# A change to a kernel

A Trainium2 kernel in raw Bass. Each change is traced through the code before it is run; then its result is given, and at the end why.

## The inputs

From the reference program:

~~~python
kernel_name = 'mk_seq_preln_d1_jaxref_r4_ae8c2d'
_drawn_inputs = setup_inputs
def setup_inputs(seed: int=0):
    np.random.seed(seed)
    _w = jnp.asarray
    def _L0_attn_setup():
        import jax, jax.numpy as jnp
        import numpy as np
        B, N, DIM, H = (2, 512, 256, 16)
        DH = DIM // H
        SCALE = DH ** (-0.5)
        def _rotary_emb(n, d, dtype):
            inv_freq = 1.0 / 10000.0 ** (jnp.arange(0, d, 2, dtype=jnp.float32) / d)
            freqs = jnp.outer(jnp.arange(n, dtype=jnp.float32), inv_freq)
            return jnp.concatenate([freqs, freqs], axis=-1).astype(dtype)
        def _rotate_half(x):
            x1, x2 = jnp.split(x, 2, axis=-1)
            return jnp.concatenate([-x2, x1], axis=-1)
        def _apply_rotary(freqs, t):
            return t * jnp.cos(freqs) + _rotate_half(t) * jnp.sin(freqs)
        key = jax.random.key(seed)
        ks = jax.random.split(key, 4)
        x = jax.random.normal(ks[0], (B, N, DIM), dtype=jnp.float32)
        Wq = jax.random.normal(ks[1], (DIM, DIM), dtype=jnp.float32) * DIM ** (-0.5)
        Wkv = jax.random.normal(ks[2], (DIM, DIM), dtype=jnp.float32) * DIM ** (-0.5)
        Wout = jax.random.normal(ks[3], (DIM, DIM), dtype=jnp.float32) * DIM ** (-0.5)
        bout = jnp.zeros((DIM,), dtype=jnp.float32)
        return {'x': x, 'Wq': Wq, 'Wkv': Wkv, 'Wout': Wout, 'bout': bout}
    _L0_attn_in = _L0_attn_setup()
    def _L0_ffn_setup():
        import jax, jax.numpy as jnp
        import numpy as np
        B, S, D = (4, 1024, 256)
        DD = 4 * D
        N_EXPERTS = 8
        CAPACITY = 1.0
        LN_EPS = 1e-05
        key = jax.random.key(seed)
        ks = jax.random.split(key, 8)
        s1 = 1.0 / np.sqrt(D)
        s2 = 1.0 / np.sqrt(DD)
        return {'x': jax.random.normal(ks[0], (B, S, D), jnp.float32), 'gate_w': jax.random.normal(ks[1], (N_EXPERTS, D), jnp.float32) * 0.02, 'ln_w': jnp.ones((D,), jnp.float32), 'ln_b': jnp.zeros((D,), jnp.float32), 'fc1s': jax.random.normal(ks[2], (N_EXPERTS, DD, D), jnp.float32) * s1, 'b1s': jax.random.normal(ks[3], (N_EXPERTS, DD), jnp.float32) * s1, 'fc2s': jax.random.normal(ks[4], (N_EXPERTS, D, DD), jnp.float32) * s2, 'b2s': jax.random.normal(ks[5], (N_EXPERTS, D), jnp.float32) * s2}
    _L0_ffn_in = _L0_ffn_setup()
    _d = {'L0_attn_x': _L0_attn_in['x'], 'L0_attn_Wq': _L0_attn_in['Wq'], 'L0_attn_Wkv': _L0_attn_in['Wkv'], 'L0_attn_Wout': _L0_attn_in['Wout'], 'L0_attn_bout': _L0_attn_in['bout'], 'L0_ffn_gate_w': _L0_ffn_in['gate_w'], 'L0_ffn_ln_w': _L0_ffn_in['ln_w'], 'L0_ffn_ln_b': _L0_ffn_in['ln_b'], 'L0_ffn_fc1s': _L0_ffn_in['fc1s'], 'L0_ffn_b1s': _L0_ffn_in['b1s'], 'L0_ffn_fc2s': _L0_ffn_in['fc2s'], 'L0_ffn_b2s': _L0_ffn_in['b2s']}
    _x0 = _d['L0_attn_x']
    _d['L0_attn_x'] = jax.random.normal(jax.random.fold_in(jax.random.key(seed), 1), (8, 1024, 256), dtype=_x0.dtype)
    del _x0
    return _d
def setup_inputs(seed=0):
    import zlib
    import numpy as np
    out = dict(_drawn_inputs(seed))
    spreads = {'L0_attn_bout': (0.0, 0.1), 'L0_ffn_ln_w': (1.0, 0.6), 'L0_ffn_ln_b': (0.0, 0.8)}
    factors = {'L0_ffn_b1s': 8.0, 'L0_ffn_b2s': 8.0}
    for name, (base, spread) in spreads.items():
        noise = np.random.default_rng([zlib.crc32(name.encode()), seed]).standard_normal(out[name].shape)
        drawn = base * np.exp(spread * noise) if base else spread * noise
        out[name] = jnp.asarray(drawn.astype(out[name].dtype))
    for name, factor in factors.items():
        out[name] = (out[name] * factor).astype(out[name].dtype)
    return out
~~~

## The kernel

This version passes the check below. Parts that the changes do not touch are left out, as marked.

~~~python
from contextlib import ExitStack
import numpy as np
import concourse.bass as bass
from concourse import mybir
F32 = mybir.dt.float32
BF16 = mybir.dt.bfloat16
I32 = mybir.dt.int32
U32 = mybir.dt.uint32
F32R = mybir.dt.float32r
ALU = mybir.AluOpType
ACT = mybir.ActivationFunctionType
AX = mybir.AxisListType
P = 128
B, N, D = 8, 1024, 256
H, DH = 16, 16
TILES = N // P
TOK = B * N
DC = D // P
HALF = DH // 2
PAIRS = H // 2
NP = B * PAIRS
PARTS = 3
EPS = 1e-5
E, FF = 8, 1024
K = TOK // E
FC = FF // P
ROW = D + E
class Alloc:
    def __init__(self, nc, ctx):
        self.nc, self.ctx = nc, ctx
    def sb(self, name, shape, dt=F32):
        return self.ctx.enter_context(self.nc.sbuf_tensor(name, shape, dt))
    def ps(self, name, shape, dt=F32):
        return self.ctx.enter_context(self.nc.psum_tensor(name, shape, dt))
    def sem(self, name):
        return self.ctx.enter_context(self.nc.semaphore(name))
def past(count, least=1):
    return not isinstance(count, int) or count >= least
class Flow:
    def __init__(self, step, passes):
        self.step, self.passes = step, passes
    def at(self, it, j, lag):
        turn = it if j >= lag else it - 1
        k = (j - lag) % self.step
        if isinstance(turn, int) and not 0 <= turn < self.passes:
            return None
        return turn, k, turn * self.step + k
    def run(self, eng, body, last_lag):
        for j in range(self.step):
            body(0, j)
        with eng.Fori(1, self.passes) as it:
            for j in range(self.step):
                body(it, j)
        for j in range(last_lag):
            body(self.passes, j)
def project(nc, x, w_qkv, rot_cos, rot_sin, ident_d, parts_dram, v_dram):
    SEQS = 2
    STEP = SEQS * TILES
    PASSES = B // SEQS
    GROUP = 4
    GROUPS = STEP // GROUP
    NORM, PROJ, TURN, BACK, CUT, LAST = 6, 7, 8, 10, 11, 12
    with ExitStack() as ctx:
# ... lines 64 to 116 left out
            def load(it, g):
                if past(it):
                    sp.wait_ge(xn_done, it * STEP + ((g + 1) * GROUP - STEP))
                sp.dma_start(xb[:, g * GROUP:(g + 1) * GROUP],
                             x_v[bass.ds(it * GROUPS + g, 1)].rearrange("o p i d -> p (o i) d")).then_inc(x_in[g], 16)
            def store(it, s):
                done = it * STEP + (s + 1) * TILES
                sp.wait_ge(part1_done, done)
                sp.wait_ge(part2_done, done)
                sp.wait_ge(part3_done, done)
                for c in range(4):
                    kind, chunk = c // 2, c % 2
                    for part in range(PARTS):
                        sp.dma_start(
                            parts_dram[bass.ds((it * SEQS + s) * H + chunk * 8, 8), kind, part],
                            parts[:, s, c, part]).then_inc(parts_out[s], 16)
                sp.wait_ge(values_done, done)
                sp.dma_start(v_dram[bass.ds(it * SEQS + s, 1)].rearrange("o r p n -> p (o r) n"),
                             values[:, s].rearrange("p r i h e -> p r (i h e)")).then_inc(v_out[s], 16)
            def body(it):
                load(it + 1, 0)
                if past(it):
                    store(it - 1, 1)
                load(it + 1, 1)
                load(it + 1, 2)
                store(it, 0)
                load(it + 1, 3)
# ... lines 144 to 160 left out
        def _(dve):
# ... lines 162 to 171 left out
            def normalise(it, k, n):
                dve.wait_ge(rstd_done, it * GROUPS + (k // GROUP + 1))
                if past(n, 2):
                    dve.wait_ge(xT_done, n - 1)
                nc.vector.tensor_scalar(xn[:, k % 2], xb[:, k], mv[:, k, 0:1], rstd[:, k:k + 1],
                                        ALU.subtract, ALU.mult).then_inc(xn_done, 1)
            def cos_product(it, k, n):
                i = k % TILES
                dve.wait_ge(qkv_done, n + 1)
                if past(n, 2):
                    dve.wait_ge(rot_done, n - 1)
                nc.vector.tensor_tensor(t_cos[:, k % 2].rearrange("p (h d) -> p h d", d=DH),
                                        qkv[:, k % 2].rearrange("p (h d) -> p h d", d=DH),
                                        cosb[:, i:i + 1, :].to_broadcast([P, 2 * H, DH]),
                                        ALU.mult).then_inc(cos_done, 1)
            def rest_of(it, k, n):
                s, i = k // TILES, k % TILES
                dve.wait_ge(part1_done, n + 1)
                if past(n, 2):
                    dve.wait_ge(part3_done, n - 1)
                nc.vector.tensor_tensor(rest[:, k % 2], ps_rT[:, k % 2], parts[:, s, :, 0, i * P:(i + 1) * P],
                                        ALU.subtract).then_inc(rest_done, 1)
            def third_part(it, k, n):
                s, i = k // TILES, k % TILES
                cols = slice(i * P, (i + 1) * P)
                dve.wait_ge(part2_done, n + 1)
                nc.vector.tensor_tensor(parts[:, s, :, 2, cols], rest[:, k % 2], parts[:, s, :, 1, cols],
                                        ALU.subtract).then_inc(part3_done, 1)
            def body(it, j):
                for stage, lag in ((statistics, 0), (normalise, NORM), (cos_product, TURN), (rest_of, CUT),
                                   (third_part, LAST)):
                    tile = flow.at(it, j, lag)
                    if tile:
                        stage(*tile)
# ... lines 206 to 208 left out
            flow.run(dve, body, LAST)
        @block.gpsimd
        def _(pool):
            def inverse_root(it, k, n):
                g = k // GROUP
                cols = slice(g * GROUP, (g + 1) * GROUP)
                pool.wait_ge(mv_done, n + 1)
                nc.gpsimd.tensor_tensor(veps[:, cols], mv[:, cols, 1], epsb[:], ALU.add).then_inc(veps_done, 1)
                pool.wait_ge(veps_done, it * GROUPS + (g + 1))
                nc.gpsimd.tensor_tensor(rstd[:, cols], veps[:, cols], mhalf[:], ALU.pow).then_inc(rstd_done, 1)
            def turn(it, k, n):
                i = k % TILES
# ... lines 221 to 225 left out
                for h in range(2):
                    nc.gpsimd.tensor_tensor(
                        ts[:, :, h * HALF:(h + 1) * HALF], src[:, :, (1 - h) * HALF:(2 - h) * HALF],
                        sinb[:, i:i + 1, h * HALF:(h + 1) * HALF].to_broadcast([P, 2 * H, HALF]),
                        ALU.mult).then_inc(sin_done, 1)
                pool.wait_ge(cos_done, n + 1)
                pool.wait_ge(sin_done, n * 2 + 2)
                if past(n, 2):
                    pool.wait_ge(rT_done, n - 1)
                    pool.wait_ge(values_done, n - 1)
                nc.gpsimd.tensor_tensor(rot[:, k % 2], t_cos[:, k % 2], t_sin[:], ALU.add).then_inc(rot_done, 1)
            def body(it, j):
                tile = flow.at(it, j, 0)
                if tile and j % GROUP == GROUP - 1:
                    inverse_root(*tile)
                tile = flow.at(it, j, TURN)
                if tile:
                    turn(*tile)
            pool.wait_ge(consts_in, 64)
            pool.wait_ge(halves_set, 2)
            flow.run(pool, body, TURN)
        @block.scalar
        def _(act):
            def turned_tokens(it, k, n):
                act.wait_ge(xT_done, n + 1)
                if past(n, 2):
                    act.wait_ge(q_done, n - 1)
                nc.scalar.copy(xnT[:, k % 2], ps_xT[:, k % 2, 0:DC]).then_inc(xnT_done, 1)
            def projected(it, k, n):
                act.wait_ge(q_done, n + 1)
                if past(n, 2):
                    act.wait_ge(rot_done, n - 1)
                nc.scalar.copy(qkv[:, k % 2], ps_q[:, k % 2]).then_inc(qkv_done, 1)
            def first_part(it, k, n):
                s, i = k // TILES, k % TILES
                if i == 0 and past(it):
                    act.wait_ge(parts_out[s], 16 * 4 * PARTS * it)
                    act.wait_ge(v_out[s], 16 * it)
                act.wait_ge(rT_done, n + 1)
                nc.scalar.copy(parts[:, s, :, 0, i * P:(i + 1) * P], ps_rT[:, k % 2]).then_inc(part1_done, 1)
                nc.scalar.copy(values[:, s, :, i],
                               rot[:, k % 2, D:2 * D].rearrange("p (r h d) -> p r h d", h=2, d=DH)
                               ).then_inc(values_done, 1)
            def second_part(it, k, n):
                s, i = k // TILES, k % TILES
                act.wait_ge(rest_done, n + 1)
                nc.scalar.copy(parts[:, s, :, 1, i * P:(i + 1) * P], rest[:, k % 2]).then_inc(part2_done, 1)
            def body(it, j):
                for stage, lag in ((turned_tokens, NORM), (projected, PROJ), (first_part, BACK), (second_part, CUT)):
                    tile = flow.at(it, j, lag)
                    if tile:
                        stage(*tile)
            flow.run(act, body, CUT)
        @block.tensor
        def _(pe):
            def turn_tokens(it, k, n):
                pe.wait_ge(xn_done, n + 1)
                if past(n, 2):
                    pe.wait_ge(xnT_done, n - 1)
                for c in range(DC):
                    mm = nc.tensor.transpose(ps_xT[:, k % 2, c], xn[:, k % 2, c * P:(c + 1) * P], ident[:])
                mm.then_inc(xT_done, 1)
            def products(it, k, n):
                pe.wait_ge(xnT_done, n + 1)
                if past(n, 2):
                    pe.wait_ge(qkv_done, n - 1)
                for c in range(DC):
                    mm = nc.tensor.matmul(ps_q[:, k % 2], xnT[:, k % 2, c], w[:, c], start=(c == 0), stop=(c == DC - 1))
                mm.then_inc(q_done, 1)
            def turn_back(it, k, n):
                pe.wait_ge(rot_done, n + 1)
                if past(n, 2):
                    pe.wait_ge(rest_done, n - 1)
                for c in range(4):
                    mm = nc.tensor.transpose(ps_rT[:, k % 2, c], rot[:, k % 2, c * P:(c + 1) * P], ident[:])
                mm.then_inc(rT_done, 1)
            def body(it, j):
                for stage, lag in ((turn_tokens, NORM), (products, PROJ), (turn_back, BACK)):
                    tile = flow.at(it, j, lag)
                    if tile:
                        stage(*tile)
            pe.wait_ge(consts_in, 64)
            flow.run(pe, body, BACK)
SLOTS = ((0, 0), (1, 1), (0, 1), (1, 0), (2, 0), (0, 2))
SLOT_ROW = ([0, 16, 32, 48, 64, 80], [64, 80, 96, 112, 0, 16])
MAX_ROW = (96, 32)
MAX_PARTS = 2
def slot_runs(h, kind):
    runs = []
    for row, of in zip(SLOT_ROW[h], SLOTS):
        part = of[kind]
        if runs and runs[-1][0] + runs[-1][2] * DH == row and runs[-1][1] + runs[-1][2] == part:
            runs[-1][2] += 1
        else:
            runs.append([row, part, 1])
    return runs
CHUNK = 512
HALVES = N // CHUNK
def attend(nc, parts_dram, v_dram, o_dram, ident_d):
    NG = 2 * TILES
    TURN_AT = 12
    with ExitStack() as ctx:
        a = Alloc(nc, ctx)
        identb = a.sb("a_identb", [P, P], BF16)
        identf = a.sb("a_identf", [P, P])
        qb = a.sb("a_q", [P, 3, 2, N], BF16)
        kb = a.sb("a_k", [P, 3, 2, N], BF16)
        v_raw = a.sb("a_v_raw", [P, 3, TILES, 2, DH])
        vb = a.sb("a_v", [P, 3, TILES, 2, 2 * DH])
        prob = a.sb("a_prob", [P, 4, N])
        mx = a.sb("a_mx", [P, TILES, 2, 2])
        nm = a.sb("a_nm", [P, TILES, 2])
        nsplit = a.sb("a_nsplit", [P, 2, MAX_PARTS, TILES], BF16)
        zero = a.sb("a_zero", [P, TILES, 2])
        mrow = a.sb("a_mrow", [2 * MAX_PARTS * TILES, P], BF16)
        oraw = a.sb("a_oraw", [P, CHUNK])
        sm = a.ps("a_sm", [P, 2, 2, CHUNK])
        st = a.ps("a_st", [P, 3, CHUNK])
        pv = a.ps("a_pv", [P, CHUNK])
        set_up = a.sem("a_set_up")
        ident_in = a.sem("a_ident_in")
        identb_set = a.sem("a_identb_set")
        qk_in = [a.sem(f"a_qk_in{i}") for i in range(3)]
        v_in = [a.sem(f"a_v_in{i}") for i in range(3)]
        v_placed = a.sem("a_v_placed")
        m_in = a.sem("a_m_in")
        o_out = a.sem("a_o_out")
        sm_done = a.sem("a_sm_done")
        max_done = a.sem("a_max_done")
        nm_done = a.sem("a_nm_done")
        n1_done = a.sem("a_n1_done")
        n2_done = a.sem("a_n2_done")
        mT_done = a.sem("a_mT_done")
        mrow_done = a.sem("a_mrow_done")
        st_done = a.sem("a_st_done")
        exp_done = a.sem("a_exp_done")
        pv_done = a.sem("a_pv_done")
        evac_done = a.sem("a_evac_done")
        block = ctx.enter_context(nc.Block())
        QK_LOADS = sum(len(slot_runs(h, kind)) for h in range(2) for kind in range(2))
        UNITS = 2 * NG
        AHEAD = NG + NG // 2
        turned = sm[0:2 * MAX_PARTS * TILES, 0, 0, 0:P // 2].bitcast(BF16)
        class Pair:
            def __init__(self, k, c, p=None):
                self.k, self.c, self.p = k, c, p
                self.n = k * 3 + c
                self.buf = c % 3
                self.turn = k + c // 3
            def plus(self, d):
                return Pair(self.k, self.c + d, None if self.p is None else self.p + d)
            def exists(self):
                return self.p is None or self.p < NP
            def first(self):
                return self.p == 0
        def pairs(eng, body):
            body(Pair(0, 0, 0))
            with eng.Fori(0, (NP - 4) // 3) as k:
                for c in range(1, 4):
                    body(Pair(k, c))
            for p in range(NP - 3, NP):
                body(Pair(0, p, p))
        @block.sync
        def _(sp):
            def load(q):
                if not (q.p is not None and q.p < 3):
                    sp.wait_ge(st_done, (q.n - 2) * UNITS)
                for h in range(2):
                    for kind, buf in ((0, qb), (1, kb)):
                        for row, part, parts in slot_runs(h, kind):
                            sp.dma_start(buf[row:row + parts * DH, q.buf, h, :],
                                         parts_dram[bass.ds(q.n * 2 + h, 1), kind, part:part + parts]
                                         .rearrange("o s d n -> (o s d) n")).then_inc(qk_in[q.buf], 16)
                if not (q.p is not None and q.p < 3):
                    sp.wait_ge(v_placed, q.n - 2)
                sp.dma_start(v_raw[:, q.buf].rearrange("p i h e -> p (i h e)"),
                             v_dram[bass.ds(q.n, 1)].rearrange("o p n -> (o p) n")).then_inc(v_in[q.buf], 16)
            def store(q):
                sp.wait_ge(evac_done, q.n + 1)
                sp.dma_start(o_dram[bass.ds(q.n, 1)].rearrange("o h c r n -> (o h c r) n"), oraw[:]).then_inc(o_out, 16)
            def max_rows(q):
                sp.wait_ge(mrow_done, q.n + 1)
                rows = MAX_PARTS * TILES
                for h in range(2):
                    sp.dma_start(qb[MAX_ROW[h]:MAX_ROW[h] + MAX_PARTS, q.buf, h, :].rearrange("r (t c) -> r t c", c=P),
                                 mrow[h * rows:(h + 1) * rows, :]).then_inc(m_in, 16)
            def body(q):
                if not q.first() and q.plus(2).exists():
                    load(q.plus(2))
                if not q.first():
                    store(q.plus(-1))
                if q.plus(1).exists():
                    max_rows(q.plus(1))
            sp.dma_start(identf[:], ident_d).then_inc(ident_in, 16)
            for p in range(3):
                load(Pair(0, p, p))
            sp.wait_ge(set_up, 7)
            max_rows(Pair(0, 0, 0))
            pairs(sp, body)
            store(Pair(0, NP - 1, NP - 1))
            sp.wait_ge(o_out, 16 * NP)
        @block.tensor
        def _(pe):
            def scores(q, g, ic):
                jt, h = g // 2, g % 2
                u = g * 2 + ic
                slot = (q.c * UNITS + u) % 3
                if g == 0 and ic == 0:
                    pe.wait_ge(m_in, (q.n + 1) * 32)
                if not (q.first() and u < 3):
                    pe.wait_ge(exp_done, q.n * UNITS + (u - 2))
                nc.tensor.matmul(st[:, slot], kb[:, q.buf, h, jt * P:(jt + 1) * P],
                                 qb[:, q.buf, h, ic * CHUNK:(ic + 1) * CHUNK],
                                 start=True, stop=True).then_inc(st_done, 1)
            def values(q, jt):
                if jt == 0:
                    pe.wait_ge(v_placed, q.n + 1)
                    if not q.first():
                        pe.wait_ge(evac_done, q.n)
                pe.wait_ge(exp_done, q.n * UNITS + 4 * jt + 4)
                for h in range(2):
                    for ic in range(HALVES):
                        row = 2 * DH * (h * HALVES + ic)
                        mm = nc.tensor.matmul(pv[row:row + 2 * DH, :], vb[:, q.buf, jt, h, :],
                                              prob[:, (2 * jt + h) % 4, ic * CHUNK:(ic + 1) * CHUNK],
                                              start=(jt == 0), stop=(jt == TILES - 1))
                mm.then_inc(pv_done, 1)
            def maxima(q, v, slot):
                qt, kc = v // 2, v % 2
                if v == 0:
                    pe.wait_ge(qk_in[q.buf], (q.turn + 1) * 16 * QK_LOADS)
                for h in range(2):
                    rows = slice(64 * h, 64 * h + 64)
                    mm = nc.tensor.matmul(sm[:, slot, h], qb[rows, q.buf, h, qt * P:(qt + 1) * P],
                                          kb[rows, q.buf, h, kc * CHUNK:(kc + 1) * CHUNK], start=True, stop=True)
                mm.then_inc(sm_done, 1)
            def turn_maxima(q):
                pe.wait_ge(n2_done, q.n + 1)
                nc.tensor.transpose(turned, nsplit[:].rearrange("p h s t -> p (h s t)"), identb[:]).then_inc(mT_done, 1)
            def body(q):
                seen = q.n * NG + AHEAD
                def unit(g):
                    ahead = q.plus(1) if g < NG // 2 else q.plus(2)
                    if ahead.exists():
                        pe.wait_ge(max_done, seen + g - 1)
                        if g == TURN_AT:
                            pe.wait_ge(mrow_done, q.n + 2)
                        maxima(ahead, (g + NG // 2) % NG, g % 2)
                for g in range(NG):
                    scores(q, g, 0)
                    if g == TURN_AT + 1:
                        unit(TURN_AT)
                    if g % 2 == 1 and g >= 3:
                        values(q, (g - 3) // 2)
                    elif g == 1 and not q.first():
                        values(q.plus(-1), TILES - 1)
                    if g == TURN_AT and q.plus(1).exists():
                        if q.plus(2).exists():
                            pe.wait_ge(max_done, seen + g - 1)
                        turn_maxima(q.plus(1))
                    scores(q, g, 1)
                    if g != TURN_AT:
                        unit(g)
            pe.wait_ge(set_up, 7)
            pe.wait_ge(identb_set, 1)
            q0, q1 = Pair(0, 0, 0), Pair(0, 1, 1)
            for v in range(NG):
                if v >= 2:
                    pe.wait_ge(max_done, v - 1)
                maxima(q0, v, v % 2)
            turn_maxima(q0)
            for v in range(NG // 2):
                pe.wait_ge(max_done, NG + v - 1)
                if v == 0:
                    pe.wait_ge(mrow_done, 1)
                maxima(q1, v, v % 2)
            pairs(pe, body)
            values(Pair(0, NP - 1, NP - 1), TILES - 1)
        @block.vector
        def _(dve):
            def reduce(q, v, s, slot):
                qt, kc = v // 2, v % 2
                if v == 0 and not q.first():
                    dve.wait_ge(nm_done, q.n)
                dve.wait_ge(sm_done, s + 1)
                nc.vector.tensor_reduce(mx[:, qt, kc, :], sm[:, slot], AX.X, ALU.max,
                                        negate=True).then_inc(max_done, 1)
                if v == NG - 1:
                    if not q.first():
                        dve.wait_ge(n2_done, q.n)
                    dve.wait_ge(max_done, (q.n + 1) * NG)
                    nc.vector.tensor_tensor(nm[:], mx[:, :, 0], mx[:, :, 1], ALU.min).then_inc(nm_done, 1)
            def body(q):
                for g in range(NG):
                    ahead = q.plus(1) if g < NG // 2 else q.plus(2)
                    if ahead.exists():
                        reduce(ahead, (g + NG // 2) % NG, q.n * NG + AHEAD + g, g % 2)
            for buf in (kb, qb):
                for h in range(2):
                    nc.vector.memset(buf[MAX_ROW[h]:MAX_ROW[h] + 32, :, h].bitcast(U32), 0).then_inc(set_up, 1)
            nc.vector.memset(zero[:], 0.0).then_inc(set_up, 1)
            nc.vector.memset(vb[:], 1.0).then_inc(set_up, 1)
            dve.wait_ge(set_up, 6)
            nc.vector.memset(kb[MAX_ROW[0]:MAX_ROW[0] + MAX_PARTS, :, 0], 1.0).then_inc(identb_set, 1)
            nc.vector.memset(kb[MAX_ROW[1]:MAX_ROW[1] + MAX_PARTS, :, 1], 1.0).then_inc(set_up, 1)
            dve.wait_ge(ident_in, 16)
            nc.vector.tensor_copy(identb[:], identf[:]).then_inc(identb_set, 1)
            for v in range(NG):
                reduce(Pair(0, 0, 0), v, v, v % 2)
            for v in range(NG // 2):
                reduce(Pair(0, 1, 1), v, NG + v, v % 2)
            pairs(dve, body)
        @block.gpsimd
        def _(pool):
            def split(q):
                part = [nsplit[:, :, s, :].rearrange("p h t -> p t h") for s in range(MAX_PARTS)]
                pool.wait_ge(nm_done, q.n + 1)
                if not q.first():
                    pool.wait_ge(mT_done, q.n)
                nc.gpsimd.tensor_tensor(part[0], nm[:], zero[:], ALU.add).then_inc(n1_done, 1)
                pool.wait_ge(n1_done, q.n + 1)
                nc.gpsimd.tensor_tensor(part[1], nm[:], part[0], ALU.subtract).then_inc(n2_done, 1)
            def place(q):
                pool.wait_ge(v_in[q.buf], (q.turn + 1) * 16)
                if not (q.p is not None and q.p < 3):
                    pool.wait_ge(pv_done, (q.n - 2) * TILES)
                nc.gpsimd.tensor_tensor(vb[:, q.buf, :, :, 0:DH], v_raw[:, q.buf],
                                        zero[:].unsqueeze(3).to_broadcast([P, TILES, 2, DH]), ALU.add
                                        ).then_inc(v_placed, 1)
            def body(q):
                split(q)
                if not q.first() and q.plus(2).exists():
                    place(q.plus(2))
            pool.wait_ge(set_up, 7)
            for p in range(3):
                place(Pair(0, p, p))
            pairs(pool, body)
        @block.scalar
        def _(act):
            def exp(q, g, ic):
                u = g * 2 + ic
                act.wait_ge(st_done, q.n * UNITS + u + 1)
                if ic == 0 and not (q.first() and g < 4):
                    act.wait_ge(pv_done, q.n * TILES + (g // 2 - 1))
                nc.scalar.activation(prob[:, g % 4, ic * CHUNK:(ic + 1) * CHUNK], st[:, (q.c * UNITS + u) % 3],
                                     ACT.Exp, scale=DH ** -0.5).then_inc(exp_done, 1)
            def evacuate(q):
                act.wait_ge(pv_done, (q.n + 1) * TILES)
                if not q.first():
                    act.wait_ge(o_out, q.n * 16)
                nc.scalar.copy(oraw[:], pv[:]).then_inc(evac_done, 1)
            def copy_max_rows(q):
                act.wait_ge(mT_done, q.n + 1)
                if not q.first():
                    act.wait_ge(m_in, q.n * 32)
                nc.scalar.copy(mrow[:], turned).then_inc(mrow_done, 1)
            def body(q):
                for g in range(NG):
                    if g == 2 and not q.first():
                        evacuate(q.plus(-1))
                    if g == TURN_AT and q.plus(1).exists():
                        copy_max_rows(q.plus(1))
                    exp(q, g, 0)
                    exp(q, g, 1)
            copy_max_rows(Pair(0, 0, 0))
            pairs(act, body)
            evacuate(Pair(0, NP - 1, NP - 1))
def finish(nc, x, o_dram, rden_dram, w_out, b_out, w_gate, ident_d, table, out, gate):
    SEQS = 2
    STEP = SEQS * TILES
    PASSES = B // SEQS
    GROUP = 2
    PROJ, STAT, NORM, TURN, LOGITS, NORM2, BACK, CENTRE, SHARE = 3, 4, 7, 8, 9, 11, 11, 12, 13
    LGROUP = 4
    with ExitStack() as ctx:
        a = Alloc(nc, ctx)
        ident = a.sb("f_ident", [P, P])
        w = a.sb("f_w", [P, DC, D])
        wg = a.sb("f_wg", [P, DC, E])
        bo = a.sb("f_bo", [PARTS, D])
        bo_rest = a.sb("f_bo_rest", [PARTS, D])
        bo_part = a.sb("f_bo_part", [PARTS, PARTS, D], BF16)
        bo_rows = a.sb("f_bo_rows", [PARTS, D], BF16)
        ones = a.sb("f_ones", [PARTS, P], BF16)
        mhalf = a.sb("f_mhalf", [P, GROUP])
        epsb = a.sb("f_epsb", [P, GROUP])
        ahead = a.sb("f_ahead", [P, 1])
        den = a.sb("f_den", [P, B, P])
        rden = a.sb("f_rden", [P, B, P])
        num = a.sb("f_num", [P, SEQS, DC, N])
        rrep = a.sb("f_rrep", [P, SEQS, DC, N])
        o = a.sb("f_o", [P, SEQS, DC, N])
        xb = a.sb("f_x", [P, STEP, D])
        x2 = a.sb("f_x2", [P, STEP, D])
        xf = a.sb("f_xf", [P, STEP, D])
        tab = a.sb("f_tab", [P, STEP, ROW])
        stats = a.sb("f_stats", [P, 2, STEP, 6])
        mv = a.sb("f_mv", [P, 2, STEP, 2])
        veps = a.sb("f_veps", [P, 2, STEP])
        rstd = a.sb("f_rstd", [P, 2, STEP])
        xfT = a.sb("f_xfT", [P, 2, DC, P])
        lT = a.sb("f_lT", [E, 2, LGROUP * P])
        lmax = a.sb("f_lmax", [P, TILES])
        lcen = a.sb("f_lcen", [P, TILES, E])
        lexp = a.sb("f_lexp", [P, TILES, E])
        lsum = a.sb("f_lsum", [P, TILES])
        lrec = a.sb("f_lrec", [P, TILES])
        ps_y = a.ps("f_ps_y", [P, 2, 512])
        ps_xT = a.ps("f_ps_xT", [P, 2, 4, P])
        ps_lT = a.ps("f_ps_lT", [P, 2, LGROUP * P])
        ps_l = a.ps("f_ps_l", [P, 2, 512])
        consts_in = a.sem("f_consts_in")
        set_up = a.sem("f_set_up")
        den_in = [a.sem("f_den_in_first"), a.sem("f_den_in_others")]
        rden_out = [a.sem("f_rden_out_first"), a.sem("f_rden_out_others")]
        num_in = [a.sem(f"f_num_in{s}") for s in range(SEQS)]
        x_in = [a.sem(f"f_x_in{s}") for s in range(SEQS)]
        out_out = [a.sem(f"f_out_out{s}") for s in range(SEQS)]
        tab_out = [a.sem(f"f_tab_out{s}") for s in range(SEQS)]
        bias_done = a.sem("f_bias_done")
        rden_done = a.sem("f_rden_done")
        o_done = a.sem("f_o_done")
        y_done = a.sem("f_y_done")
        x2_done = a.sem("f_x2_done")
        stats_done = [a.sem(f"f_stats_done{v}") for v in range(2)]
        mv_done = [a.sem(f"f_mv_done{v}") for v in range(2)]
        veps_done = [a.sem(f"f_veps_done{v}") for v in range(2)]
        rstd_done = [a.sem(f"f_rstd_done{v}") for v in range(2)]
        xf_done = a.sem("f_xf_done")
        xT_done = a.sem("f_xT_done")
        xfT_done = a.sem("f_xfT_done")
        logits_done = a.sem("f_logits_done")
        lT_done = a.sem("f_lT_done")
        back_done = a.sem("f_back_done")
        yn_done = a.sem("f_yn_done")
        base_done = a.sem("f_base_done")
        lmax_done = a.sem("f_lmax_done")
        lcen_done = a.sem("f_lcen_done")
        lexp_done = a.sem("f_lexp_done")
        lsum_done = a.sem("f_lsum_done")
        lrec_done = a.sem("f_lrec_done")
        gate_done = a.sem("f_gate_done")
        scores_done = a.sem("f_scores_done")
        block = ctx.enter_context(nc.Block())
        x_v = x.rearrange("b (i p) d -> b p i d", p=P)
        out_v = out.rearrange("b (i p) d -> b p i d", p=P)
        table_v = table.rearrange("(b i p) e -> b p i e", p=P, i=TILES)
        HC = PAIRS // DC
        NUM_LOADS = DC * HALVES + DC
        flow = Flow(STEP, PASSES)
        def one(v):
            return bass.ds(v, 1)
        def tiles_of(s):
            return slice(s * TILES, (s + 1) * TILES)
        @block.sync
        def _(sp):
            def load_num(it, s):
                b = it * SEQS + s
                if past(it):
                    sp.wait_ge(o_done, DC * SEQS * it + DC * (s + 1 - SEQS))
                for ch in range(DC):
                    for c in range(HALVES):
                        sp.dma_start(num[:, s, ch, c * CHUNK:(c + 1) * CHUNK],
                                     o_dram[bass.ds(b * PAIRS + ch * HC, HC), :, c, 0:DH, :]
                                     .rearrange("n h r x -> (n h) r x")).then_inc(num_in[s], 16)
            def load_rrep(it, s):
                b = it * SEQS + s
                for ch in range(DC):
                    sp.dma_start(rrep[:, s, ch],
                                 rden_dram[one(b), ch * 64:(ch + 1) * 64].rearrange("o (k q) n -> (o k) (q n)", q=TILES)
                                 .unsqueeze(1).to_broadcast([2 * HC, DH, N])).then_inc(num_in[s], 16)
            def load_x(it, s):
                if past(it):
                    sp.wait_ge(x2_done, it * STEP + (s + 1 - SEQS) * TILES)
                sp.dma_start(xb[:, tiles_of(s)], x_v[one(it * SEQS + s)].rearrange("o p i d -> p (o i) d")
                             ).then_inc(x_in[s], 16)
            def load_den(b):
                sp.dma_start(den[:, b], o_dram[bass.ds(b * PAIRS, PAIRS), :, :, DH, :]
                             .rearrange("n h c (f x) -> (n h c) f x", x=P)).then_inc(den_in[b > 0], 16)
            def store_rden(b):
                sp.dma_start(rden_dram[b], rden[:, b]).then_inc(rden_out[b > 0], 16)
            def store_out(it, s):
                sp.wait_ge(base_done, it * STEP + (s + 1) * TILES)
                sp.dma_start(out_v[one(it * SEQS + s)].rearrange("o p i d -> p (o i) d"), x2[:, tiles_of(s)]
                             ).then_inc(out_out[s], 16)
            def store_tab(it, s):
                done = it * STEP + (s + 1) * TILES
                sp.wait_ge(yn_done, done)
                sp.wait_ge(scores_done, done)
                sp.dma_start(table_v[one(it * SEQS + s)].rearrange("o p i e -> p (o i) e"), tab[:, tiles_of(s)]
                             ).then_inc(tab_out[s], 16)
            def body(it):
                load_num(it + 1, 0)
                load_rrep(it + 1, 0)
                if past(it):
                    store_tab(it - 1, 0)
                    store_out(it - 1, 1)
                load_x(it + 1, 0)
                load_num(it + 1, 1)
                load_rrep(it + 1, 1)
                if past(it):
                    store_tab(it - 1, 1)
                store_out(it, 0)
                load_x(it + 1, 1)
            load_den(0)
            load_num(0, 0)
            sp.wait_ge(rden_done, 1)
            store_rden(0)
            sp.dma_start(bo[:], b_out.rearrange("(o n) -> o n", o=1).to_broadcast([PARTS, D])).then_inc(consts_in, 16)
            sp.dma_start(ident[:], ident_d).then_inc(consts_in, 16)
            sp.dma_start(w[:], w_out.rearrange("(c p) n -> p c n", p=P)).then_inc(consts_in, 16)
            sp.dma_start(wg[:], w_gate).then_inc(consts_in, 16)
            sp.wait_ge(rden_out[0], 16)
            load_rrep(0, 0)
            load_x(0, 0)
            for b in range(1, B):
                load_den(b)
            load_num(0, 1)
            load_x(0, 1)
            for b in range(1, B):
                sp.wait_ge(rden_done, b + 1)
                store_rden(b)
            sp.wait_ge(rden_out[1], 16 * (B - 1))
            load_rrep(0, 1)
# ... lines 750 to 759 left out
            for s in range(SEQS):
                sp.wait_ge(out_out[s], 16 * PASSES)
                sp.wait_ge(tab_out[s], 16 * PASSES)
        @block.gpsimd
        def _(pool):
            def divide(it, k, n):
                s = k // TILES
                pool.wait_ge(num_in[s], 16 * NUM_LOADS * (it + 1))
                if past(n, STEP):
                    pool.wait_ge(y_done, n - TILES)
                for ch in range(DC):
                    nc.gpsimd.tensor_tensor(o[:, s, ch], num[:, s, ch], rrep[:, s, ch], ALU.mult).then_inc(o_done, 1)
            def inverse_root(v, it, k, n):
                cols = slice(k + 1 - GROUP, k + 1)
                count = it * (STEP // GROUP) + (k // GROUP + 1)
                pool.wait_ge(mv_done[v], n + 1)
                nc.gpsimd.tensor_tensor(veps[:, v, cols], mv[:, v, cols, 1], epsb[:], ALU.add).then_inc(veps_done[v], 1)
                pool.wait_ge(veps_done[v], count)
                nc.gpsimd.tensor_tensor(rstd[:, v, cols], veps[:, v, cols], mhalf[:], ALU.pow
                                        ).then_inc(rstd_done[v], 1)
            def base(it, k, n):
                pool.wait_ge(xf_done, n + 1)
                nc.gpsimd.tensor_tensor(x2[:, k], x2[:, k], xf[:, k], ALU.add).then_inc(base_done, 1)
            def body(it, j):
                for v, lag in ((0, STAT), (1, TURN)):
# ... lines 785 to 791 left out
                if tile and j % TILES == 0:
                    divide(*tile)
            pool.wait_ge(set_up, 3)
            flow.run(pool, body, TURN)
        @block.vector
        def _(dve):
            def residual(it, k, n):
                s = k // TILES
                if k % TILES == 0:
                    dve.wait_ge(x_in[s], 16 * (it + 1))
                    if past(it):
                        dve.wait_ge(out_out[s], 16 * it)
                dve.wait_ge(y_done, n + 1)
                nc.vector.tensor_tensor(x2[:, k], ps_y[:, k % 2, 0:D], xb[:, k], ALU.add).then_inc(x2_done, 1)
            def statistics(v, buf, made, it, k, n):
                dve.wait_ge(made, n + 1)
                nc.vector.bn_stats(stats[:, v, k], buf[:, k]).then_inc(stats_done[v], 1)
                if k % GROUP == GROUP - 1:
                    groups = it * (STEP // GROUP) * (GROUP + 1)
                    dve.wait_ge(stats_done[v], groups + (k // GROUP + 1) * (GROUP + 1) - 1)
                    nc.vector.memset(ahead[:], 0.0).then_inc(stats_done[v], 1)
                    for t in range(k + 1 - GROUP, k + 1):
                        nc.vector.bn_aggr(mv[:, v, t], stats[:, v, t]).then_inc(mv_done[v], 1)
            def normalise(it, k, n):
                dve.wait_ge(rstd_done[0], it * (STEP // GROUP) + (k // GROUP + 1))
                nc.vector.tensor_scalar(xf[:, k], x2[:, k], mv[:, 0, k, 0:1], rstd[:, 0, k:k + 1],
                                        ALU.subtract, ALU.mult).then_inc(xf_done, 1)
            def normalise_again(it, k, n):
                s = k // TILES
                if k % TILES == 0 and past(it):
                    dve.wait_ge(tab_out[s], 16 * it)
                dve.wait_ge(rstd_done[1], it * (STEP // GROUP) + (k // GROUP + 1))
                nc.vector.tensor_scalar(tab[:, k, 0:D], xf[:, k], mv[:, 1, k, 0:1], rstd[:, 1, k:k + 1],
                                        ALU.subtract, ALU.mult).then_inc(yn_done, 1)
            def centre(it, k, n):
                s = k // TILES
                count = it * SEQS + (s + 1)
                lg = ps_l[:, s, 0:TILES * E].rearrange("p (i e) -> p i e", e=E)
                dve.wait_ge(back_done, it * (STEP // LGROUP) + (k + 1) // LGROUP)
                nc.vector.tensor_reduce(lmax[:], lg, AX.X, ALU.max).then_inc(lmax_done, 1)
                dve.wait_ge(lmax_done, count)
                nc.vector.tensor_tensor(lcen[:], lg, lmax[:].unsqueeze(2).to_broadcast([P, TILES, E]),
                                        ALU.subtract).then_inc(lcen_done, 1)
# ... lines 835 to 860 left out
            def body(it, j):
# ... lines 862 to 883 left out
                if tile and tile[1] % TILES == TILES - 1:
                    share(*tile)
            nc.vector.memset(mhalf[:], -0.5).then_inc(set_up, 1)
            nc.vector.memset(epsb[:], EPS).then_inc(set_up, 1)
            nc.vector.memset(ones[:], 1.0).then_inc(set_up, 1)
            dve.wait_ge(den_in[0], 16)
            nc.vector.reciprocal(rden[:, 0], den[:, 0]).then_inc(rden_done, 1)
# ... lines 891 to 894 left out
            def turned(it, k, n):
                act.wait_ge(xT_done, n + 1)
                if past(n, 2):
                    act.wait_ge(logits_done, n - 1)
                nc.scalar.copy(xfT[:, k % 2], ps_xT[:, k % 2, 0:DC]).then_inc(xfT_done, 1)
            def turned_logits(it, k, n):
                group = it * (STEP // LGROUP) + k // LGROUP
                act.wait_ge(logits_done, n + 1)
                if past(group, 2):
                    act.wait_ge(back_done, group - 1)
                nc.scalar.copy(lT[:, (k // LGROUP) % 2], ps_lT[0:E, (k // LGROUP) % 2]).then_inc(lT_done, 1)
            def exponential(it, k, n):
                s = k // TILES
                act.wait_ge(lcen_done, it * SEQS + (s + 1))
                if past(n, TILES):
                    act.wait_ge(gate_done, it * SEQS + s)
                nc.scalar.activation(lexp[:], lcen[:], ACT.Exp).then_inc(lexp_done, 1)
            def scores(it, k, n):
                s = k // TILES
                act.wait_ge(gate_done, it * SEQS + (s + 1))
                if past(it):
                    act.wait_ge(tab_out[s], 16 * it)
                nc.scalar.copy(tab[:, tiles_of(s), D:ROW], gate[:, bass.ds(it * STEP + s * TILES, TILES), :]
                               ).then_inc(scores_done, TILES)
# ... lines 919 to 931 left out
        def _(pe):
# ... lines 933 to 942 left out
            def turn(it, k, n):
                pe.wait_ge(xf_done, n + 1)
                if past(n, 2):
                    pe.wait_ge(xfT_done, n - 1)
                for c in range(DC):
                    mm = nc.tensor.transpose(ps_xT[:, k % 2, c], xf[:, k, c * P:(c + 1) * P], ident[:])
                mm.then_inc(xT_done, 1)
# ... lines 950 to 969 left out
            def body(it, j):
                for stage, lag in ((project_tile, PROJ), (turn, TURN), (logits, LOGITS)):
                    tile = flow.at(it, j, lag)
                    if tile:
                        stage(*tile)
                tile = flow.at(it, j, BACK)
                if tile and tile[1] % LGROUP == LGROUP - 1:
                    turn_back(*tile)
            pe.wait_ge(consts_in, 64)
            pe.wait_ge(set_up, 3)
            pe.wait_ge(bias_done, 3 * PARTS)
            flow.run(pe, body, BACK)
ROUNDS = 15
LEVELS = 4
def choose(nc, gate, consts, places_hi, places_lo):
    GROUP = TOK // 16
    GC = GROUP // P
    with ExitStack() as ctx:
        a = Alloc(nc, ctx)
        ident = a.sb("c_ident", [P, P])
        same = a.sb("c_same", [P, P])
        before = a.sb("c_before", [P, P])
# ... lines 992 to 1024 left out
        def _(sp):
            for buf, name in ((ident, "ident"), (same, "same"), (before, "before"), (bits, "bits")):
                sp.dma_start(buf[:], consts[name]).then_inc(consts_in, 16)
        @block.tensor
        def _(pe):
# ... lines 1030 to 1050 left out
        def _(dve):
# ... lines 1052 to 1059 left out
            SET_UP, EACH = 3, LEVELS + 2
# ... lines 1061 to 1113 left out
def experts(nc, table, consts, fc1, fc2, b1, b2, ln_w, ln_b, places_hi, places_lo, out):
    TT = TOK // P
    KT = K // P
    HK = KT // 2
    WIDE = HK * P
    with ExitStack() as ctx:
# ... lines 1120 to 1132 left out
        rows_p = a.sb("e_rows_p", [P, KT])
        idx = a.sb("e_idx", [P, 2, KT], U32)
        y = a.sb("e_y", [P, KT, ROW])
        wk = a.sb("e_wk", [P, 2, KT])
# ... lines 1137 to 1187 left out
        ONEHOTS = TT + 2
        LISTED_AT = 6
        GROUPS = 2 * DC
        HG = 2 * FC
        out_rows = out.rearrange("b n d -> (b n) d")
        def group_of(buf, g):
            return buf[:, g % FC, (g // FC) * WIDE:(g // FC + 1) * WIDE]
        def each(eng, step):
            for k in range(2):
                step(k, k, 2)
            with eng.Fori(1, E // 2 - 1) as it:
                for k in range(2):
                    step(it * 2 + k, k, 2)
            step(E - 2, 0, 1)
            step(E - 1, 1, 0)
        @block.sync
        def _(sp):
            def load(e, k):
                if past(e):
                    sp.wait_ge(w1_low_done, e)
                sp.dma_start(w1[:], fc1[bass.ds(e, 1)].rearrange("o (c p) f -> p (o c) f", p=P)).then_inc(w1_in, 16)
                if past(e, 2):
                    sp.wait_ge(gelu_done, HG * (e - 1))
                sp.dma_start(b1b[:, k], b1[bass.ds(e, 1)].rearrange("o p f -> (o p) f")).then_inc(w1_in, 16)
                if past(e):
                    sp.wait_ge(w2_low_done, e)
                sp.dma_start(w2[:], fc2[bass.ds(e, 1)].rearrange("o (c p) d -> p (o c) d", p=P)).then_inc(w2_in, 16)
                if past(e, 2):
                    sp.wait_ge(biased_done, KT * (e - 1))
                sp.dma_start(b2b[:, k], b2[bass.ds(e, 1)].to_broadcast([P, D])).then_inc(w2_in, 16)
            for buf, src in ((ident, consts["ident"]), (iota, consts["iota"]), (tile_no, consts["tile_no"]),
                             (row_no, consts["row_no"]), (lnw, ln_w), (lnb, ln_b)):
                sp.dma_start(buf[:], src).then_inc(consts_in, 16)
            for k in range(2):
                load(k, k)
# ... lines 1223 to 1227 left out
        def _(dve):
# ... lines 1229 to 1242 left out
            def onehots(tiles):
                for t in tiles:
                    nc.vector.tensor_scalar(at_lo[:, t], iota16[:], lo[:, t:t + 1], None, ALU.is_equal
                                            ).then_inc(onehots_done, 1)
# ... lines 1247 to 1278 left out
            def cut_w1(e):
                dve.wait_ge(w1_in, 32 * (e + 1))
                if past(e):
                    dve.wait_ge(h_done, HG * e)
                nc.vector.tensor_copy(w1_high[:], w1[:]).then_inc(w1_high_done, 1)
            def cut_w2(e):
                dve.wait_ge(w2_in, 32 * (e + 1))
                if past(e):
                    dve.wait_ge(o_done, KT * e)
                nc.vector.tensor_copy(w2_high[:], w2[:]).then_inc(w2_high_done, 1)
            def low_hidden(e, g):
                dve.wait_ge(hT_high_done, HG * e + g + 1)
                nc.vector.tensor_tensor(group_of(hT_low, g), hT[:, g % 4], group_of(hT_high, g), ALU.subtract
                                        ).then_inc(hT_low_done, 1)
# ... lines 1293 to 1334 left out
            each(dve, step)
        @block.gpsimd
        def _(pool):
            def carry_waits(n):
                if past(n):
                    pool.wait_ge(ahead_done, n)
                nc.gpsimd.tensor_tensor(ahead[:], row_no[:], row_no[:], ALU.add).then_inc(ahead_done, 1)
            def gather(e, k, first):
                pool.wait_ge(idx_done, e + 1)
# ... lines 1344 to 1347 left out
                for i in range(KT):
                    nc.gpsimd.indirect_dma_start(
                        out=y[:, i], out_offset=None, in_=table,
                        in_offset=bass.IndirectOffsetOnAxis(ap=idx[:, k, i:i + 1], axis=0)).then_inc(gathered[i // HK], 16)
            def low_w1(e):
                pool.wait_ge(w1_high_done, e + 1)
                nc.gpsimd.tensor_tensor(w1_low[:], w1[:], w1_high[:], ALU.subtract).then_inc(w1_low_done, 1)
            def step(e, k, follow):
                pool.wait_ge(w2_high_done, e + 1)
                nc.gpsimd.tensor_tensor(w2_low[:], w2[:], w2_high[:], ALU.subtract).then_inc(w2_low_done, 1)
                if follow > 0:
                    gather(e + 1, 1 - k, (KT + 1) * e + 1)
# ... lines 1360 to 1363 left out
                for i in range(KT):
                    pool.wait_ge(ob_done, KT * e + i + 1)
                    carry_waits((KT + 1) * e + 1 + min(follow, 1) + i)
                    nc.gpsimd.indirect_dma_start(
                        out=out_rows, out_offset=bass.IndirectOffsetOnAxis(ap=idx[:, k, i:i + 1], axis=0),
                        in_=ob[:, i], in_offset=None, compute_op=ALU.add).then_inc(scattered, 16)
# ... lines 1370 to 1390 left out
            def list_tokens(e):
                pe.wait_ge(onehots_done, ONEHOTS * (e + 1))
                if past(e):
                    pe.wait_ge(idx_done, e)
                for t in range(TT):
                    mm = nc.tensor.matmul(ps_i[:, 0:2 * KT], at_lo[:, t], number[:, t].rearrange("p v k -> p (v k)"),
                                          start=(t == 0), stop=(t == TT - 1))
                mm.then_inc(listed, 1)
# ... lines 1399 to 1407 left out
            def one_pass(to, weights, moving, first, last):
                return nc.tensor.matmul(to, weights, moving, start=first, stop=last)
# ... lines 1410 to 1451 left out
def block_kernel(nc, t, out):
    parts = nc.dram_tensor("qkv_parts", (B * H, 2, PARTS, DH, N), BF16).ap()
    values = nc.dram_tensor("values", (B, PAIRS, P, TILES * 2 * DH), F32).ap()
    o = nc.dram_tensor("attended", (NP, 2, HALVES, 2 * DH, CHUNK), F32).ap()
    rden = nc.dram_tensor("reciprocal_denominators", (B, P, P), F32).ap()
    table = nc.dram_tensor("token_table", (TOK, ROW), F32).ap()
# ... lines 1458 to 1472 left out
    def by_tile(v):
        return v.reshape(TILES, P, DH).transpose(1, 0, 2)
# ... lines 1475 to 1502 left out
def kernel(**inputs):
# ... lines 1504 to 1507 left out
    for name, value in {**constants(), **layout(**{n: np.asarray(v) for n, v in inputs.items()})}.items():
        value = np.ascontiguousarray(value)
        arrays[f"in_{name}_dram"] = value
        aps[name] = nc.dram_tensor(f"in_{name}_dram", value.shape, mybir.dt.from_np(value.dtype),
                                   kind="ExternalInput").ap()
    out = nc.dram_tensor("out_0_dram", (B, N, D), F32, kind="ExternalOutput").ap()
# ... lines 1514 to 1517 left out
~~~

## The check

Each version is built for the chip and then run in the instruction-level simulator with its race detector on. The run must end, and the outputs must be finite and agree with the reference within bounds. A version can fail by a data race, a semaphore race, a deadlock, NaN or inf, wrong values, a read of memory that it has not written, or a refusal by the build. The simulator fills memory that was never written with NaN and refuses most reads of bytes that still belong to an earlier tile.

## Change 1, to the kernel above

~~~diff
--- before.py
+++ after.py
@@ -419,7 +419,7 @@
             sp.dma_start(identf[:], ident_d).then_inc(ident_in, 16)
             for p in range(3):
                 load(Pair(0, p, p))
-            sp.wait_ge(set_up, 7)
+            sp.wait_ge(set_up, 8)
             max_rows(Pair(0, 0, 0))
             pairs(sp, body)
             store(Pair(0, NP - 1, NP - 1))
@@ -486,19 +486,19 @@
                     scores(q, g, 1)
                     if g != TURN_AT:
                         unit(g)
-            pe.wait_ge(set_up, 7)
-            pe.wait_ge(identb_set, 1)
             q0, q1 = Pair(0, 0, 0), Pair(0, 1, 1)
             for v in range(NG):
                 if v >= 2:
                     pe.wait_ge(max_done, v - 1)
                 maxima(q0, v, v % 2)
+            pe.wait_ge(identb_set, 1)
             turn_maxima(q0)
             for v in range(NG // 2):
                 pe.wait_ge(max_done, NG + v - 1)
                 if v == 0:
                     pe.wait_ge(mrow_done, 1)
                 maxima(q1, v, v % 2)
+            pe.wait_ge(set_up, 8)
             pairs(pe, body)
             values(Pair(0, NP - 1, NP - 1), TILES - 1)
         @block.vector
@@ -523,11 +523,9 @@
             for buf in (kb, qb):
                 for h in range(2):
                     nc.vector.memset(buf[MAX_ROW[h]:MAX_ROW[h] + 32, :, h].bitcast(U32), 0).then_inc(set_up, 1)
-            nc.vector.memset(zero[:], 0.0).then_inc(set_up, 1)
-            nc.vector.memset(vb[:], 1.0).then_inc(set_up, 1)
             dve.wait_ge(set_up, 6)
-            nc.vector.memset(kb[MAX_ROW[0]:MAX_ROW[0] + MAX_PARTS, :, 0], 1.0).then_inc(identb_set, 1)
-            nc.vector.memset(kb[MAX_ROW[1]:MAX_ROW[1] + MAX_PARTS, :, 1], 1.0).then_inc(set_up, 1)
+            for h in range(2):
+                nc.vector.memset(kb[MAX_ROW[h]:MAX_ROW[h] + MAX_PARTS, :, h], 1.0).then_inc(set_up, 1)
             dve.wait_ge(ident_in, 16)
             nc.vector.tensor_copy(identb[:], identf[:]).then_inc(identb_set, 1)
             for v in range(NG):
@@ -556,7 +554,9 @@
                 split(q)
                 if not q.first() and q.plus(2).exists():
                     place(q.plus(2))
-            pool.wait_ge(set_up, 7)
+            nc.gpsimd.memset(zero[:], 0.0).then_inc(set_up, 1)
+            nc.gpsimd.memset(vb[:], 1.0).then_inc(set_up, 1)
+            pool.wait_ge(set_up, 8)
             for p in range(3):
                 place(Pair(0, p, p))
             pairs(pool, body)
~~~

### Trace

1. The diff, hunk by hunk.
 - Sync in `attend`: the wait before `max_rows(Pair(0, 0, 0))` goes from `set_up` 7 to 8.
 - Tensor: `set_up` 7 and `identb_set` 1 leave the head of the queue. `identb_set` 1 now stands before `turn_maxima(q0)`, and `set_up` 8 before `pairs(pe, body)`. Buffers concerned: `qb`, `kb`, `sm`, `nsplit`, `identb`, `vb`.
 - Vector: the memsets of `zero` and `vb` go. Both `kb` row memsets now increment `set_up`; the first used to increment `identb_set`.
 - GpSimd: memsets of `zero` and `vb` are added, each incrementing `set_up`, then a wait for 8 in place of 7.

2. Counting `set_up`. Vector gives 4 (two buffers times two h), GpSimd gives 2, and the last two `kb` memsets give 2, for a total of 8. Every final wait asks for 8, so each one needs all eight increments. No printed line still asks for 7.

3. The intermediate `dve.wait_ge(set_up, 6)`. Can different increments meet it? Before it, only the 4 Vector memsets and the 2 GpSimd memsets can fire; increments 7 and 8 come from Vector instructions behind this wait. Value 6 therefore needs all six, whichever engine finishes first. It implies that the zeroing of `kb[96:128, :, 0]` and `kb[32:64, :, 1]` has completed, which the ones memsets on `kb[96:98]` and `kb[32:34]` need as a write after write. The wait is exact.

4. Could the new dependence of Vector on GpSimd close a cycle? GpSimd issues its two memsets with no wait in front, so 6 is always reached. Vector then issues its two row memsets and 8 is reached. `dve.wait_ge(ident_in, 16)` is met by the first DMA in Sync, which precedes Sync's wait for 8. `load` for p = 0, 1, 2 skips both of its waits, so Sync reaches its `set_up` wait freely. No cycle appears here.

5. Tensor without the early wait: what does `maxima(q0, ...)` read? It reads `qb[rows, 0, h]` and `kb[rows, 0, h]`, with rows 0..63 for h = 0 and 64..127 for h = 1. The Vector memsets write rows 96..127 at h = 0 and rows 32..63 at h = 1. For h = 0, 0..63 against 96..127 is disjoint; for h = 1, 64..127 against 32..63 is disjoint. Who writes the rows that are read? `SLOT_ROW[0]` is 0, 16, 32, 48, 64, 80, so the loads fill 0..95; `SLOT_ROW[1]` fills 64..127 and 0..31. At v = 0 `pe.wait_ge(qk_in[q.buf], (q.turn + 1) * 16 * QK_LOADS)` waits for the full count of buffer 0, and v = 0 of q1 does so for buffer 1. The Trainium skill (DMA page) states that a full completion count means the data landed. The early maxima need nothing from `set_up`.

6. PSUM in the same stretch. `maxima` writes `sm[:, v % 2, h]` for v = 0 and 1 unguarded, as first uses of both slots; the Vector memsets touch only SBUF. From v = 2, `max_done` >= v - 1 orders the write after the `tensor_reduce` of v - 2. At v = 15 it asks for 14, and reduces 0..13 cover slot 1's last reader, 13. The bank discipline does not rest on `set_up`.

7. `turn_maxima(q0)` reads `nsplit` and `identb`. Does `identb_set` 1 now mean the right thing? Its only remaining increment is on `nc.vector.tensor_copy(identb[:], identf[:])`, so value 1 is that copy's completion, and the copy itself follows `ident_in` 16. The wait stands directly in front of `turn_maxima(q0)`. `nsplit` is covered by `n2_done` 1. The transpose writes `turned`, which aliases `sm` slot 0; `n2_done` 1 follows `nm_done` 1, which follows `max_done` 16, so every reduce of q0 has finished. Closed.

8. Can `n2_done` 1 be reached? GpSimd passes `set_up` 8, runs `place` for p = 0..2 (waits `v_in`, loaded unconditionally by Sync), then `split(q0)` waits `nm_done` 1. That needs Vector's 16 reduces, hence Tensor's 16 maxima, which now need only `qk_in` and `max_done`. Scalar's `copy_max_rows(Pair(0, 0, 0))` then waits `mT_done` 1 and gives `mrow_done` 1, which q1's v = 0 needs. Next Tensor meets `set_up` 8, which depends on no Tensor instruction. Sync's `max_rows` needs `mrow_done` 1 and then gives `m_in` 32 for `scores` of q0. The start-up chain completes.

9. `zero` on GpSimd: `place` and `split` read it. The Trainium skill (GPSIMD page) warns that consecutive Pool instructions do not order the cores against each other. Is a semaphore between? `pool.wait_ge(set_up, 8)` needs both GpSimd memsets complete, so write to read is ordered. No other printed user of `zero` exists in `attend`.

10. `vb`: shape [128, 3, 8, 2, 32] in F32, memset to 1.0 on GpSimd. `place` overwrites columns 0..15 for each buffer after the same wait for 8, so the memset cannot land on top of placed values. Columns 16..31 stay 1.0 as the denominator column source. Tensor's `values` reads all 32 columns: `v_placed` n + 1 and the `set_up` 8 in front of `pairs` both precede it. The first read is `values(q, 0)` at g = 3 of pair 0. For a middle trip, n = 3, `place` writes buffer 0 after `pv_done` (3 - 2) * 8 = 8, and columns 16..31 remain untouched. At the last, n = 63, nothing new applies.

11. `scores` reads all 128 rows of `kb` and `qb`. Rows 98..127 at h = 0 and 34..63 at h = 1 are zeros from Vector, rows 96..97 and 32..33 of `kb` are ones, and those rows of `qb` come from `max_rows`. Every `scores` call is inside `pairs(pe, body)`, behind `pe.wait_ge(set_up, 8)`. Both `kb` row memsets count in that 8, so h = 0 is included although it left `identb_set`. The DMA into `qb[96:98]` and `qb[32:34]` follows Sync's wait for 8 and thus the zeroing of `qb`.

12. Legality and phase entry. The new memsets are F32, in SBUF, over 128 partitions starting at 0; the skill lists `memset` among GpSimd's operations. Contention on the shared port with Vector costs time, not data. Could the now unguarded GpSimd memsets hit buffers of `project`? Vector's own memsets and Sync's loads open the same block without a wait in both versions, so the boundary must already separate engines. The end of `project`'s Sync queue is left out and unchanged by the diff.

13. Weighing. No count is short, no cycle forms, and no access lost its order. The riskiest new access is the set of `maxima` matmuls running while Vector still zeroes rows of the same `qb` and `kb` columns; `rows = slice(64 * h, 64 * h + 64)` against `MAX_ROW = (96, 32)` keeps the partitions disjoint. Next is the GpSimd memset of `vb` ahead of `place`, closed by `pool.wait_ge(set_up, 8)`. The forecast is that the version passes.

Verdict before the run: it passes the check (chance of passing: 95 in 100).

### Result

The version passed the check.

## Why change 1 passed

A near version failed with a data race:

~~~text
RaceCondition: Serialization hazard (Pool instruction with Q7 core 6 writing SBUF partitions 96-111 then Pool instruction with Q7 core 0 writing SBUF partitions 96-111): the earlier instruction is Pool instruction #231 and engine Pool is only synchronized with Pool instructions through #229 when the current instruction issues; two Q7 cores both reading, or both writing, the same 16 SBUF partitions at the same time can corrupt data and hang the Pool engine (seen on trn2 hardware). Make the Pool engine wait for the earlier instruction's completion before it issues the current one.
Earlier instruction:
[cut]
~~~

From that version to this one:

~~~diff
--- before.py
+++ after.py
@@ -521,4 +521,10 @@
                     if ahead.exists():
                         reduce(ahead, (g + NG // 2) % NG, q.n * NG + AHEAD + g, g % 2)
+            for buf in (kb, qb):
+                for h in range(2):
+                    nc.vector.memset(buf[MAX_ROW[h]:MAX_ROW[h] + 32, :, h].bitcast(U32), 0).then_inc(set_up, 1)
+            dve.wait_ge(set_up, 6)
+            for h in range(2):
+                nc.vector.memset(kb[MAX_ROW[h]:MAX_ROW[h] + MAX_PARTS, :, h], 1.0).then_inc(set_up, 1)
             dve.wait_ge(ident_in, 16)
             nc.vector.tensor_copy(identb[:], identf[:]).then_inc(identb_set, 1)
@@ -551,10 +557,5 @@
             nc.gpsimd.memset(zero[:], 0.0).then_inc(set_up, 1)
             nc.gpsimd.memset(vb[:], 1.0).then_inc(set_up, 1)
-            for buf in (kb, qb):
-                for h in range(2):
-                    nc.gpsimd.memset(buf[MAX_ROW[h]:MAX_ROW[h] + 32, :, h].bitcast(U32), 0).then_inc(set_up, 1)
-            pool.wait_ge(set_up, 6)
-            for h in range(2):
-                nc.gpsimd.memset(kb[MAX_ROW[h]:MAX_ROW[h] + MAX_PARTS, :, h], 1.0).then_inc(set_up, 1)
+            pool.wait_ge(set_up, 8)
             for p in range(3):
                 place(Pair(0, p, p))
~~~

The easiest place to break is the start of the Pool queue in `attend`. `nc.gpsimd.memset(zero[:], 0.0)` and `nc.gpsimd.memset(vb[:], 1.0)` issue with no wait between them. Both start at partition 0 and span 128, so each Q7 core writes the same 16 partitions in both. The printed `place` and `split` operands also start at 0, and `pool.wait_ge(set_up, 8)` orders them behind both memsets.

The near version also put the `MAX_ROW` memsets on Pool, directly behind these two. An operand starting at 96 gives partitions 96-111 to core 0; one starting at 0 gives them to core 6. The message names exactly those cores. Core 6 on 96-111 needs a start at 0, so the earlier instruction is `zero` or `vb`, likely `vb`; the later is likely the `kb` memset at `MAX_ROW[0]`. No wait stood between them, and their different buffers did not help.

The rule comes from the message: the same 16 partitions must not be written by two cores of unwaited Pool instructions. Here the offset memsets are on `nc.vector`, which takes them out of the Pool queue. `dve.wait_ge(set_up, 6)` still orders the zeroing before the ones, and all eight increments precede `scores`.

On a chip. No chip run of this version is shown, and a pass in the simulator leaves that open.

The trace in hindsight. The forecast was right. Steps 2, 3, 5, 9 and 11 carried it: the count of 8, the exact 6, the disjoint rows and the waits before use. The trace never compared start partitions of neighbouring Pool instructions: step 9 tested only write to read, and step 12 only legality, port contention and phase entry. Its riskiest access, the early `maxima`, was not the one that broke nearby. Step 12's "the boundary must already separate engines" is an inference, with part of `project` left out; the pass settles it only for the simulator.

To carry over. When memsets move to GpSimd, compare the start partitions of consecutive Pool operands, even on different buffers: where the starts map one 16-partition group to different Q7 cores, both reading or both writing it, a wait for the earlier instruction's completion or an explicit drain must stand between them.
